# Embedding lookup, pairwise field attention with softmax, and a three-layer MLP

A Trainium2 kernel in raw Bass, and a series of changes to it. Each change is traced through the code, then its result is given.

The batch of 1024 is worked in 8 tiles of 128 samples, each of 16 iterations of 8 rows, with one hand-written instruction stream per engine. GpSimd gathers 33 embedding rows per sample, the tensor engine transposes them, and the scalar engine copies them into one of two slots of `fields`, where 16 wrapped columns let the vector engine form all 528 field pairs as shifted products in `inner`. The tensor engine multiplies `inner` by the attention weights into `main_psum`, the scalar engine applies ReLU into `fm`, and `score` accumulates scores into `scores_psum`. While the next tile is under way, the softmax of the previous tile is computed, split into high and low parts, transposed, and multiplied with field data reloaded from DRAM. Counting semaphores such as `main_done`, `relu_done` and `fields_copied` order the engines, and a three-layer tower runs at the end.

## The inputs

The reference program's inputs, by name, type and shape:

~~~text
r_gnn_feature: float32 [1024, 128]
ids: int32 [1024, 33]
tbl_0: float32 [1250, 128]
tbl_1: float32 [1000, 128]
tbl_2: float32 [125000, 128]
tbl_3: float32 [1250, 128]
tbl_4: float32 [1000, 128]
tbl_5: float32 [1250, 128]
tbl_6: float32 [1000, 128]
tbl_7: float32 [1000, 128]
tbl_8: float32 [12500, 128]
tbl_9: float32 [1000, 128]
tbl_10: float32 [1250, 128]
tbl_11: float32 [1000, 128]
tbl_12: float32 [1250, 128]
tbl_13: float32 [1250, 128]
tbl_14: float32 [1250, 128]
tbl_15: float32 [1000, 128]
tbl_16: float32 [1250, 128]
tbl_17: float32 [1250, 128]
tbl_18: float32 [12500, 128]
tbl_19: float32 [1000, 128]
tbl_20: float32 [1250, 128]
tbl_21: float32 [1000, 128]
tbl_22: float32 [1000, 128]
tbl_23: float32 [12500, 128]
tbl_24: float32 [1250, 128]
tbl_25: float32 [1250, 128]
tbl_26: float32 [12500, 128]
tbl_27: float32 [12500, 128]
tbl_28: float32 [1000, 128]
tbl_29: float32 [1000, 128]
tbl_30: float32 [1000, 128]
tbl_31: float32 [12500, 128]
tbl_32: float32 [12500, 128]
W_top1: float32 [384, 512]
b_top1: float32 [512]
W_top2: float32 [512, 256]
b_top2: float32 [256]
W_top3: float32 [256, 1]
L0_rec_attn_W: float32 [128, 128]
L0_rec_attn_b: float32 [128]
~~~

## The kernel

This version passes the check below.

~~~python
import concourse.bass as bass
from concourse import mybir
from contextlib import ExitStack
BATCH, FIELDS, DIM, GNN = 1024, 33, 128, 128
VOCAB = [1250, 1000, 125000, 1250, 1000, 1250, 1000, 1000, 12500, 1000, 1250, 1000, 1250, 1250, 1250, 1000, 1250,
         1250, 12500, 1000, 1250, 1000, 1000, 12500, 1250, 1250, 12500, 12500, 1000, 1000, 1000, 12500, 12500]
HIDDEN1, HIDDEN2 = 512, 256
def dlrm_tower_kernel(nc, gnn_t, ids, tables, w_top1, b_top1, w_top2, b_top2, w_top3, attn_w_t, attn_b, out):
    fp32, fp32r, int32, uint32 = mybir.dt.float32, mybir.dt.float32r, mybir.dt.int32, mybir.dt.uint32
    ALU, ACT, AX = mybir.AluOpType, mybir.ActivationFunctionType, mybir.AxisListType
    P = 128
    TILES = BATCH // P
    SHIFTS = (FIELDS - 1) // 2
    PAIRS = SHIFTS * FIELDS
    HALF = PAIRS // 2
    WRAPPED = FIELDS + SHIFTS
    GROUPS, QUADS = 4, P // 4
    ITERS = QUADS // 2
    ROWS = 2 * GROUPS
    UNITS = ROWS // 2
    FINAL = 16
    FSTEPS = P // FINAL
    CHUNK = FINAL // 2
    EVEN = FIELDS + 1
    PARTS = 3 * FIELDS
    TGROUPS = (FIELDS + 3) // 4
    SPLIT = UNITS - 1
    LOW_PART_STEPS = 3
    LOW_FIELDS = FIELDS // LOW_PART_STEPS
    STEP_SLOTS = 8
    U_WEIGHTS, U_FINAL, U_NEXT = 2, 3, 12
    U_LOOKUPS = 11
    FINAL_AFTER = (5, 7)
    GATHERS = FIELDS // U_LOOKUPS
    SPLIT = UNITS // 2
    FULL = UNITS - SPLIT
    LOW_PART_STEPS = 3
    LOW_FIELDS = FIELDS // LOW_PART_STEPS
    STEP_SLOTS = 6
    assert GATHERS * U_LOOKUPS == FIELDS and U_NEXT + 1 + LOW_PART_STEPS == ITERS and U_FINAL + FSTEPS + 1 == U_NEXT
    low_scratch = nc.dram_tensor("low_scratch", (BATCH, FIELDS, DIM), fp32).ap()
    raw_scratch = nc.dram_tensor("raw_scratch", (BATCH, FIELDS, DIM), fp32).ap()
    with ExitStack() as ctx:
        def sb(name, shape, dt=fp32):
            return ctx.enter_context(nc.sbuf_tensor(name, shape, dt))
        def sem(name):
            return ctx.enter_context(nc.semaphore(name))
        index = sb("index", [P, FIELDS], int32)
        rows = sb("rows", [P, FIELDS, DIM])
        low = sb("low", [P, 2, LOW_FIELDS, DIM])
        fields = sb("fields", [P, 2, P, WRAPPED])
        inner = sb("inner", [P, UNITS, 2, PAIRS])
        inner_high = sb("inner_high", [P, SPLIT, 2, PAIRS], fp32r)
        inner_low = sb("inner_low", [P, SPLIT, 2, PAIRS], fp32r)
        fm = sb("fm", [P, 2, GROUPS, PAIRS])
        gnn = sb("gnn", [P, BATCH])
        gnn_col = sb("gnn_col", [P, 2, GROUPS, QUADS])
        zeros = sb("zeros", [P, GROUPS])
        weights = sb("weights", [P, FIELDS * (WRAPPED + 1)])
        weight_parts = sb("weight_parts", [P, FIELDS, PARTS], fp32r)
        weights_t = sb("weights_t", [P, EVEN, P], fp32r)
        field_parts = sb("field_parts", [P, 2, CHUNK, DIM], fp32r)
        weighted = sb("weighted", [P, FINAL, FIELDS])
        attn_out = sb("attn_out", [P, BATCH])
        ident = sb("ident", [P, P])
        attn_w = sb("attn_w", [P, GNN])
        attn_w_high = sb("attn_w_high", [P, GNN], fp32r)
        attn_w_low = sb("attn_w_low", [P, GNN], fp32r)
        attn_bias = sb("attn_bias", [P, 1])
        w1 = sb("w1", [P, 3, HIDDEN1])
        w2 = sb("w2", [P, HIDDEN1 // P, HIDDEN2])
        w3 = sb("w3", [P, HIDDEN2 // P])
        b1 = sb("b1", [P, HIDDEN1 // P])
        b2 = sb("b2", [P, HIDDEN2 // P])
        neg_max = sb("neg_max", [P, 2])
        total = sb("total", [P, 3])
        result = sb("result", [1, BATCH])
        h1 = fields[:, :, :, :].rearrange("p a b f -> p (a b f)")[:, 0:4 * BATCH].rearrange("p (m b) -> p m b", m=4)
        h2 = rows[:, :, :].rearrange("p f d -> p (f d)")[:, 0:2 * BATCH].rearrange("p (m b) -> p m b", m=2)
        main_psum = ctx.enter_context(nc.psum_tensor("main_psum", [P, 2, 2, 512], fp32))
        scores_psum = ctx.enter_context(nc.psum_tensor("scores_psum", [P, 2, 512], fp32))
        side_psum = ctx.enter_context(nc.psum_tensor("side_psum", [P, 2, 512], fp32))
        index_loaded = sem("index_loaded")
        consts_loaded = sem("consts_loaded")
        tower_loaded = sem("tower_loaded")
        gathered = sem("gathered")
        first_gathered = [sem(f"first_gathered{third}") for third in range(LOW_PART_STEPS)]
        raw_stored = sem("raw_stored")
        low_stored = [sem(f"low_stored{half}") for half in range(2)]
        LOW_STORES = (2 * 16, 16)
        parts_loaded = [sem(f"parts_loaded{c}") for c in range(2)]
        last_parts_loaded = [sem(f"last_parts_loaded{c}") for c in range(STEP_SLOTS)]
        stored = sem("stored")
        ident_zeroed = sem("ident_zeroed")
        ident_made = sem("ident_made")
        buffers_cleared = sem("buffers_cleared")
        full_ready = sem("full_ready")
        staged = sem("staged")
        high_made = sem("high_made")
        split_ready = sem("split_ready")
        attn_w_split = sem("attn_w_split")
        main_done = sem("main_done")
        relu_done = sem("relu_done")
        gnn_col_cleared = sem("gnn_col_cleared")
        gnn_col_ready = sem("gnn_col_ready")
        scored = sem("scored")
        max_ready = sem("max_ready")
        neg_max_ready = sem("neg_max_ready")
        exp_done = sem("exp_done")
        softmax_step = sem("softmax_step")
        parts_ready = sem("parts_ready")
        weights_filled = sem("weights_filled")
        weights_copied = sem("weights_copied")
        final_filled = sem("final_filled")
        final_multiplied = sem("final_multiplied")
        final_summed = sem("final_summed")
        ONE = 1
        fields_filled = sem("fields_filled")
        fields_copied = sem("fields_copied")
        fields_wrapped = sem("fields_wrapped")
        low_masked = sem("low_masked")
        low_made = sem("low_made")
        w1_summed = sem("w1_summed")
        layer_filled = sem("layer_filled")
        layer_copied = sem("layer_copied")
        waits_passed = sem("waits_passed")
        SOFTMAX_STEPS = 4
        TOWER_COLUMNS = [slice(0, BATCH // 2), slice(BATCH // 2, BATCH - P), slice(BATCH - P, BATCH)]
        TOWER_JOBS = [(cols, layer, m) for cols in TOWER_COLUMNS
                      for layer, outputs in enumerate((HIDDEN1 // P, HIDDEN2 // P, 1)) for m in range(outputs)]
        TOWER_LAST = len(TOWER_JOBS) * 2 // 3
        TOWER_EARLY = HIDDEN1 // P
        step_banks = (side_psum, scores_psum)
        def last_slot(slot):
            if slot < 2:
                return field_parts[:, slot, :, :]
            buffer, at = ((inner_high, slot - 2) if slot < 4 else (inner_low, slot - 4))
            flat = buffer[:, :, :, :].rearrange("p u r q -> p (u r q)")
            return flat[:, CHUNK * DIM * at:CHUNK * DIM * (at + 1)].rearrange("p (b d) -> p b d", d=DIM)
        def wait(eng, semaphore, value):
            if not isinstance(value, int) or value > 0:
                eng.wait_ge(semaphore, value)
        def wait_apart(eng, *waits):
            for semaphore, value in waits:
                eng.wait_ge(semaphore, value)
                eng.sem_inc(waits_passed, 1)
        block = ctx.enter_context(nc.Block())
        @block.sync
        def _(sp):
            def load_index(T):
                sp.dma_start(index[:, :], ids[bass.ts(T, P), :]).then_inc(index_loaded, 16)
            def load_parts(T):
                wait_apart(sp, (raw_stored, 16 * (T + 1)),
                           *((low_stored[half], LOW_STORES[half] * (T + 1)) for half in range(2)))
                with sp.Fori(0, FSTEPS) as k:
                    sp.wait_ge(final_filled, FSTEPS * T + k + ONE)
                    for c in range(2):
                        for part, source in enumerate((raw_scratch, low_scratch, raw_scratch)):
                            src = source[bass.ds(P * T + FINAL * k + CHUNK * c, CHUNK), :, :]
                            dst = field_parts[part * FIELDS:(part + 1) * FIELDS, c, :, :].bitcast(fp32)
                            sp.dma_start(dst, src.rearrange("b j d -> j b d")).then_inc(parts_loaded[c], 16)
            def store_rows(T):
                if isinstance(T, int) and T == 0:
                    for landed in first_gathered:
                        sp.wait_ge(landed, 16 * LOW_FIELDS)
                else:
                    sp.wait_ge(gathered, 16 * FIELDS * T)
                sp.dma_start(raw_scratch[bass.ts(T, P), :, :], rows[:, :, :]).then_inc(raw_stored, 16)
                for third in range(LOW_PART_STEPS):
                    n = LOW_PART_STEPS * T + third
                    wait_apart(sp, (low_made, n + 1))
                    dst = low_scratch[bass.ts(T, P), LOW_FIELDS * third:LOW_FIELDS * (third + 1), :]
                    sp.dma_start(dst, low[:, third % 2, :, :]).then_inc(low_stored[third % 2], 16)
            def tile(T, has_prev, has_next):
                if has_next:
                    load_index(T + 1)
                if has_prev:
                    load_parts(T - 1)
                if has_next:
                    store_rows(T + 1)
            load_index(0)
            sp.dma_start(attn_w[:, :], attn_w_t).then_inc(consts_loaded, 16)
            sp.dma_start(attn_bias[:, :], attn_b).then_inc(consts_loaded, 16)
            sp.dma_start(gnn[:, :], gnn_t).then_inc(consts_loaded, 16)
            sp.dma_start(w1[:, :, :], w_top1.rearrange("(k p) n -> p k n", p=P)).then_inc(tower_loaded, 16)
            sp.dma_start(w2[:, :, :], w_top2.rearrange("(k p) n -> p k n", p=P)).then_inc(tower_loaded, 16)
            sp.dma_start(w3[:, :], w_top3).then_inc(tower_loaded, 16)
            sp.dma_start(b1[:, :], b_top1).then_inc(tower_loaded, 16)
            sp.dma_start(b2[:, :], b_top2).then_inc(tower_loaded, 16)
            store_rows(0)
            tile(0, False, True)
            with sp.Fori(1, TILES - 1) as T:
                tile(T, True, True)
            tile(TILES - 1, True, False)
            T = TILES - 1
            sp.wait_ge(raw_stored, 16 * TILES)
            for half in range(2):
                sp.wait_ge(low_stored[half], LOW_STORES[half] * TILES)
            sp.wait_ge(main_done, 2 * BATCH)
            sp.wait_ge(final_filled, FSTEPS * T + ONE)
            for chunk in range(2 * FSTEPS):
                slot = chunk % STEP_SLOTS
                if chunk >= STEP_SLOTS:
                    sp.wait_ge(final_filled, FSTEPS * T + (chunk - STEP_SLOTS) // 2 + 1 + ONE)
                for part, source in enumerate((raw_scratch, low_scratch, raw_scratch)):
                    src = source[P * T + CHUNK * chunk:P * T + CHUNK * (chunk + 1), :, :]
                    dst = last_slot(slot)[part * FIELDS:(part + 1) * FIELDS, :, :].bitcast(fp32)
                    sp.dma_start(dst, src.rearrange("b j d -> j b d")).then_inc(last_parts_loaded[slot], 16)
            sp.wait_ge(layer_copied, len(TOWER_JOBS))
            sp.dma_start(out.rearrange("b o -> o b"), result[:, :]).then_inc(stored, 16)
            sp.wait_ge(stored, 16)
        @block.gpsimd
        def _(pool):
            def gather(T, f):
                if f == 0:
                    wait(pool, index_loaded, 16 * (T + 1))
                    if not (isinstance(T, int) and T == 0):
                        wait_apart(pool, (fields_filled, TGROUPS * T), (raw_stored, 16 * T),
                                   (low_made, LOW_PART_STEPS * T))
                nc.gpsimd.indirect_dma_start(
                    out=rows[:, f, :], out_offset=None, in_=tables[f],
                    in_offset=bass.IndirectOffsetOnAxis(ap=index[:, f:f + 1], axis=0)).then_inc(
                        first_gathered[f // LOW_FIELDS] if isinstance(T, int) and T == 0 else gathered, 16)
            def set_column(T, u, s, first=False):
                t = 2 * u + s
                before = QUADS - 2 + s if first else t - 2
                if not first or not (isinstance(T, int) and T == 0):
                    wait_apart(pool, (scored, 2 * (ITERS * T + u) + s - 1))
                nc.gpsimd.tensor_copy(gnn_col[:, s, :, bass.ds(before, 1)].rearrange("p g o -> p (g o)"),
                                      zeros[:, :]).then_inc(gnn_col_cleared, 1)
                nc.gpsimd.tensor_copy(gnn_col[:, s, :, bass.ds(t, 1)].rearrange("p g o -> p (g o)"),
                                      gnn[:, bass.ts(T, P)].rearrange("p (g t) -> p g t", g=GROUPS)
                                      [:, :, bass.ds(t, 1)].rearrange("p g o -> p (g o)")).then_inc(gnn_col_ready, 1)
            def tile(T, has_next):
                for u in range(U_LOOKUPS):
                    for s in range(2):
                        set_column(T, u, s, u == 0)
                    if has_next:
                        for f in range(GATHERS * u, GATHERS * (u + 1)):
                            gather(T + 1, f)
                with pool.Fori(U_LOOKUPS, ITERS) as u:
                    for s in range(2):
                        set_column(T, u, s)
            for f in range(FIELDS):
                gather(0, f)
            nc.gpsimd.memset(ident[:, :], 0.0).then_inc(ident_zeroed, 1)
            nc.gpsimd.memset(zeros[:, :], 0.0)
            nc.gpsimd.memset(gnn_col[:, :, :, :], 0.0).then_inc(ident_zeroed, 1)
            pool.wait_ge(ident_zeroed, 2)
            nc.gpsimd.affine_select(out=ident[:, :], in_=ident[:, :], compare_op=ALU.not_equal, fill=1.0, base=0,
                                    pattern=[[-1, P]], channel_multiplier=1).then_inc(ident_made, 1)
            pool.wait_ge(consts_loaded, 48)
            tile(0, True)
            with pool.Fori(1, TILES - 1) as T:
                tile(T, True)
            tile(TILES - 1, False)
        @block.vector
        def _(dve):
            def wrap_fields(T):
                dve.wait_ge(fields_copied, TGROUPS * (T + 1))
                f = fields[:, bass.ds(T % 2, 1), :, :].rearrange("p o b f -> p (o b) f")
                nc.vector.tensor_copy(f[:, :, FIELDS:WRAPPED], f[:, :, 0:SHIFTS]).then_inc(fields_wrapped, 1)
                dve.wait_ge(fields_wrapped, T + 1)
            def product(T, u, n):
                t = 2 * u + n // 2
                it = ITERS * T + u
                if not (isinstance(it, int) and it == 0):
                    if n % 2 == 0:
                        dve.wait_ge(main_done, 2 * (ROWS * (it - 1) + 2 * (n + 1)))
                    else:
                        dve.wait_ge(split_ready, SPLIT * (it - 1) + n // 2 + 1)
                start = (T % 2) * (P * WRAPPED) + (GROUPS // 2 * (n % 2) * QUADS + t) * WRAPPED
                row = 2 * P * WRAPPED
                left = bass.AP(fields, start, [[row, P], [QUADS * WRAPPED, 2], [0, SHIFTS], [1, FIELDS]])
                right = bass.AP(fields, start + 1, [[row, P], [QUADS * WRAPPED, 2], [1, SHIFTS], [1, FIELDS]])
                nc.vector.tensor_tensor(inner[:, n, :, :].rearrange("p r (k i) -> p r k i", k=SHIFTS), left, right,
                                        ALU.mult).then_inc(staged if n % 2 else full_ready, 1)
            def remainder(T, u, n):
                it = ITERS * T + u
                dve.wait_ge(high_made, SPLIT * it + n // 2 + 1)
                nc.vector.tensor_tensor(inner_low[:, n // 2, :, :], inner[:, n, :, :],
                                        inner_high[:, n // 2, :, :].bitcast(fp32), ALU.subtract).then_inc(split_ready, 1)
            def iteration(T, u, after=None, between={}, first=None):
                if first:
                    first()
                for n in range(UNITS):
                    if n % 2 == 0:
                        product(T, u, n)
                    else:
                        remainder(T, u, n)
                        if after:
                            product(*after, n)
                    if n in between:
                        between[n]()
            def make_low(T, third):
                n = LOW_PART_STEPS * T + third
                part = rows[:, LOW_FIELDS * third:LOW_FIELDS * (third + 1), :]
                to = low[:, third % 2, :, :]
                wait(dve, low_stored[third % 2], LOW_STORES[third % 2] * T + (16 if third == 2 else 0))
                nc.vector.tensor_scalar(to.bitcast(uint32), part.bitcast(uint32), 0xFFFFF000, None,
                                        ALU.bitwise_and).then_inc(low_masked, 1)
                dve.wait_ge(low_masked, n + 1)
                nc.vector.tensor_tensor(to, part, to, ALU.subtract).then_inc(low_made, 1)
            square = weights[:, 0:FIELDS * WRAPPED].rearrange("p (i j) -> p i j", j=WRAPPED)
            def softmax_max(T):
                dve.wait_ge(scored, QUADS * (T + 1))
                nc.vector.tensor_reduce(neg_max[:, 0:1], scores_psum[:, :, 0:HALF], AX.XY, ALU.max).then_inc(max_ready, 1)
                dve.wait_ge(max_ready, T + 1)
                nc.vector.tensor_scalar(neg_max[:, 1:2], neg_max[:, 0:1], -1.0, None, ALU.mult).then_inc(neg_max_ready, 1)
            def softmax_norm(T):
                dve.wait_ge(exp_done, T + 1)
                nc.vector.reciprocal(total[:, 1:2], total[:, 0:1]).then_inc(softmax_step, 1)
                dve.wait_ge(softmax_step, SOFTMAX_STEPS * T + 1)
                nc.vector.tensor_scalar(total[:, 2:3], total[:, 1:2], 100.0, None, ALU.mult).then_inc(softmax_step, 1)
                nc.vector.tensor_copy(square[:, SHIFTS + 1:FIELDS, 0:SHIFTS],
                                      square[:, SHIFTS + 1:FIELDS, FIELDS:WRAPPED]).then_inc(softmax_step, 1)
            def softmax_high(T):
                dve.wait_ge(softmax_step, SOFTMAX_STEPS * T + 3)
                nc.vector.tensor_scalar(
                    weight_parts[:, :, 0:2 * FIELDS].rearrange("p i (c j) -> p i c j", c=2),
                    square[:, :, None, 0:FIELDS].to_broadcast([P, FIELDS, 2, FIELDS]),
                    total[:, 2:3], None, ALU.mult).then_inc(softmax_step, 1)
            def softmax_low(T):
                dve.wait_ge(softmax_step, SOFTMAX_STEPS * T + 4)
                nc.vector.scalar_tensor_tensor(
                    weight_parts[:, :, 2 * FIELDS:PARTS], square[:, :, 0:FIELDS], total[:, 2:3],
                    weight_parts[:, :, 0:FIELDS].bitcast(fp32), ALU.mult, ALU.subtract).then_inc(parts_ready, 1)
            def final(T, k, banks=side_psum):
                step = FSTEPS * T + k
                dve.wait_ge(final_filled, step + 1 + ONE)
                dve.wait_ge(final_summed, step + ONE)
                f = fields[:, bass.ds(T % 2, 1), bass.ds(FINAL * k, FINAL), 0:FIELDS].rearrange(
                    "p o (c b) f -> p (o c) b f", c=2)
                nc.vector.tensor_tensor(
                    weighted[:, :, :].rearrange("p (c b) f -> p c b f", c=2),
                    banks[:, :, 0:CHUNK * EVEN].rearrange("p c (b f) -> p c b f", f=EVEN)[:, :, :, 0:FIELDS],
                    f, ALU.mult).then_inc(final_multiplied, 1)
                dve.wait_ge(final_multiplied, step + 1 + ONE)
                nc.vector.tensor_reduce(attn_out[:, bass.ds(P * T + FINAL * k, FINAL)], weighted[:, :, :], AX.X,
                                        ALU.add).then_inc(final_summed, 1)
            def tile(T, has_prev, has_next):
                if has_prev:
                    iteration(T, 0, (T, 1), {2: lambda: softmax_max(T - 1), 3: lambda: softmax_norm(T - 1)})
                    iteration(T, 1, (T, 2), {1: lambda: softmax_high(T - 1), 3: lambda: softmax_low(T - 1)})
                else:
                    iteration(T, 0, (T, 1))
                    iteration(T, 1, (T, 2))
                iteration(T, 2, (T, 3))
                iteration(T, U_FINAL, (T, U_FINAL + 1))
                iteration(T, U_FINAL + 1, (T, U_FINAL + 2))
                with dve.Fori(U_FINAL + 2, U_NEXT) as u:
                    iteration(T, u, (T, u + 1), first=(lambda: final(T - 1, u - (U_FINAL + 2))) if has_prev else None)
                if has_prev:
                    wait_apart(dve, (weights_filled, TGROUPS * T))
                if has_next:
                    wait_apart(dve, (gathered, 16 * FIELDS * (T + 1)))
                iteration(T, U_NEXT, (T, U_NEXT + 1), {3: lambda: make_low(T + 1, 0)} if has_next else {},
                          first=(lambda: final(T - 1, FSTEPS - 1)) if has_prev else None)
                for third in (1, 2):
                    u = U_NEXT + third
                    iteration(T, u, (T, u + 1), {0: lambda: make_low(T + 1, third)} if has_next else {})
                if has_next:
                    iteration(T, ITERS - 1, (T + 1, 0), {0: lambda: wrap_fields(T + 1)})
                else:
                    iteration(T, ITERS - 1)
            dve.sem_inc(final_multiplied, ONE)
            dve.sem_inc(final_summed, ONE)
            nc.vector.memset(weights[:, :], 0.0)
            nc.vector.memset(weights_t[:, :, :].bitcast(fp32), 0.0).then_inc(buffers_cleared, 1)
            dve.wait_ge(consts_loaded, 48)
            nc.vector.tensor_copy(attn_w_high[:, :], attn_w[:, :]).then_inc(attn_w_split, 1)
            dve.wait_ge(attn_w_split, 1)
            nc.vector.tensor_tensor(attn_w_low[:, :], attn_w[:, :], attn_w_high[:, :].bitcast(fp32),
                                    ALU.subtract).then_inc(attn_w_split, 1)
            dve.wait_ge(tower_loaded, 80)
            nc.vector.tensor_tensor(w1[:, 0, :], w1[:, 0, :], w1[:, 2, :], ALU.add).then_inc(w1_summed, 1)
            for third in range(LOW_PART_STEPS):
                dve.wait_ge(first_gathered[third], 16 * LOW_FIELDS)
                if third == LOW_PART_STEPS - 1:
                    wrap_fields(0)
                    for n in (1, 3):
                        product(0, 0, n)
                make_low(0, third)
            tile(0, False, True)
            with dve.Fori(1, TILES - 1) as T:
                tile(T, True, True)
            tile(TILES - 1, True, False)
            softmax_max(TILES - 1)
            softmax_norm(TILES - 1)
            softmax_high(TILES - 1)
            softmax_low(TILES - 1)
            for k in range(FSTEPS):
                final(TILES - 1, k, step_banks[k % 2])
        @block.scalar
        def _(act):
            def relu(T, u, b):
                n = P * T + ROWS * u + b
                s, g = b // GROUPS, b % GROUPS
                if g == 0:
                    wait(act, scored, 2 * (ITERS * T + u) + s - 1)
                if b // 2 % 2 == 0:
                    act.wait_ge(main_done, 2 * (n + 1))
                    nc.scalar.activation(fm[:, s, g, :].rearrange("p (c h) -> p c h", c=2),
                                         main_psum[:, b % 2, :, 0:HALF], ACT.Relu,
                                         bias=attn_bias[:, 0:1]).then_inc(relu_done, 2)
                    return
                for c in range(2):
                    act.wait_ge(main_done, 2 * n + c + 1)
                    nc.scalar.activation(fm[:, s, g, c * HALF:(c + 1) * HALF], main_psum[:, b % 2, c, 0:HALF],
                                         ACT.Relu, bias=attn_bias[:, 0:1]).then_inc(relu_done, 1)
            def exponentials(T):
                act.wait_ge(neg_max_ready, T + 1)
                at = weights[:, :].rearrange("p (i w) -> p w i", w=WRAPPED + 1)[:, 1:1 + SHIFTS, :]
                nc.scalar.activation(at.rearrange("p (c k) i -> p c k i", c=2),
                                     scores_psum[:, :, 0:HALF].rearrange("p c (k i) -> p c k i", i=FIELDS),
                                     ACT.Exp, bias=neg_max[:, 1:2], accum_out=total[:, 0:1]).then_inc(exp_done, 1)
            def copy_weights(T, m):
                n = min(4, FIELDS - 4 * m)
                act.wait_ge(weights_filled, TGROUPS * T + m + 1)
                nc.scalar.activation(weights_t[0:PARTS, 4 * m:4 * m + n, :],
                                     side_psum[0:PARTS, m % 2, 0:n * P].rearrange("p (i b) -> p i b", b=P),
                                     ACT.Copy).then_inc(weights_copied, 1)
            def copy_fields(T, m):
                n = min(4, FIELDS - 4 * m)
                act.wait_ge(fields_filled, TGROUPS * T + m + 1)
                f = fields[:, bass.ds(T % 2, 1), :, 4 * m:4 * m + n].rearrange("p o b f -> p f (o b)")
                nc.scalar.activation(f, side_psum[:, m % 2, 0:n * P].rearrange("p (f b) -> p f b", b=P),
                                     ACT.Copy).then_inc(fields_copied, 1)
            def high(T, u, n):
                it = ITERS * T + u
                act.wait_ge(staged, SPLIT * it + n // 2 + 1)
                if not (isinstance(it, int) and it == 0):
                    act.wait_ge(main_done, 2 * (ROWS * (it - 1) + 2 * (n + 1)))
                nc.scalar.activation(inner_high[:, n // 2, :, :], inner[:, n, :, :], ACT.Copy).then_inc(high_made, 1)
            def iteration(T, u, after=None, also=None):
                for b in range(ROWS):
                    relu(T, u, b)
                    if after and b % 4 == 3:
                        high(*after, b // 2)
                    if also:
                        also(b)
                if also:
                    also(ROWS)
            def tile(T, has_prev, has_next):
                def after_scores(b):
                    if b == 2:
                        exponentials(T - 1)
                iteration(T, 0, (T, 1), after_scores if has_prev else None)
                iteration(T, 1, (T, 2))
                iteration(T, U_WEIGHTS, (T, U_WEIGHTS + 1), (lambda m: copy_weights(T - 1, m)) if has_prev else None)
                with act.Fori(U_FINAL, U_NEXT) as u:
                    iteration(T, u, (T, u + 1))
                if has_prev:
                    act.wait_ge(final_multiplied, FSTEPS * T + ONE)
                iteration(T, U_NEXT, (T, U_NEXT + 1), (lambda m: copy_fields(T + 1, m)) if has_next else None)
                with act.Fori(U_NEXT + 1, ITERS - 1) as u:
                    iteration(T, u, (T, u + 1))
                iteration(T, ITERS - 1, (T + 1, 0) if has_next else None)
            def tower(job):
                cols, layer, m = TOWER_JOBS[job]
                width = cols.stop - cols.start
                act.wait_ge(layer_filled, job + 1)
                if layer == 2:
                    nc.scalar.activation(result[0:1, cols], main_psum[0:1, job % 2, 0, 0:width],
                                         ACT.Copy).then_inc(layer_copied, 1)
                else:
                    to, bias = ((h1, b1), (h2, b2))[layer]
                    nc.scalar.activation(to[:, m, cols], main_psum[:, job % 2, 0, 0:width], ACT.Relu,
                                         bias=bias[:, m:m + 1]).then_inc(layer_copied, 1)
            for m in range(TGROUPS):
                copy_fields(0, m)
            act.wait_ge(consts_loaded, 48)
            act.wait_ge(buffers_cleared, 1)
            for n in (1, 3):
                high(0, 0, n)
            tile(0, False, True)
            with act.Fori(1, TILES - 1) as T:
                tile(T, True, True)
            tile(TILES - 1, True, False)
            exponentials(TILES - 1)
            act.wait_ge(tower_loaded, 80)
            for job in range(TOWER_EARLY):
                tower(job)
            for m in range(TGROUPS):
                copy_weights(TILES - 1, m)
            for job in range(TOWER_EARLY, len(TOWER_JOBS)):
                tower(job)
        @block.tensor
        def _(pe):
            def main(T, u, b):
                n = P * T + ROWS * u + b
                unit, row = b // 2, b % 2
                if row == 0:
                    it = ITERS * T + u
                    if unit % 2 == 0:
                        pe.wait_ge(full_ready, FULL * it + unit // 2 + 1)
                    else:
                        pe.wait_ge(split_ready, SPLIT * it + unit // 2 + 1)
                for c in range(2):
                    wait(pe, relu_done, 2 * (n - 2) + c + 1)
                    half = slice(c * HALF, (c + 1) * HALF)
                    if unit % 2 == 0:
                        passes = [(attn_w, inner[:, unit, row, half])]
                    else:
                        high, low_ = inner_high[:, unit // 2, row, half], inner_low[:, unit // 2, row, half]
                        passes = [(attn_w_high, high), (attn_w_low, high), (attn_w_high, low_)]
                    for i, (w, x) in enumerate(passes):
                        last = nc.tensor.matmul(main_psum[:, b % 2, c, 0:HALF], w[:, :], x, start=i == 0,
                                                stop=i == len(passes) - 1)
                    last.then_inc(main_done, 1)
            def score(T, u, s, start=False, stop=False):
                q = 2 * (ITERS * T + u) + s
                pe.wait_ge(relu_done, 2 * GROUPS * (q + 1))
                pe.wait_ge(gnn_col_ready, q + 1)
                if start:
                    wait(pe, exp_done, T)
                for c in range(2):
                    for g in range(GROUPS):
                        last = nc.tensor.matmul(scores_psum[QUADS * g:QUADS * (g + 1), c, 0:HALF], gnn_col[:, s, g, :],
                                                fm[:, s, g, c * HALF:(c + 1) * HALF], start=start, stop=stop)
                last.then_inc(scored, 1)
            def transpose_weights(T, m):
                if m == 0:
                    pe.wait_ge(parts_ready, T + 1)
                    pe.wait_ge(fields_copied, TGROUPS * (TILES if isinstance(T, int) else T + 2))
                elif m >= 2:
                    pe.wait_ge(weights_copied, TGROUPS * T + m - 1)
                for i in range(4 * m, min(4 * m + 4, FIELDS)):
                    last = nc.tensor.transpose(side_psum[0:PARTS, m % 2, (i - 4 * m) * P:(i - 4 * m + 1) * P],
                                               weight_parts[:, i, :].bitcast(fp32), ident[:, :])
                last.then_inc(weights_filled, 1)
            def transpose_fields(T, m):
                if m == 0:
                    if not (isinstance(T, int) and T == 0):
                        pe.wait_ge(gathered, 16 * FIELDS * T)
                    if not (isinstance(T, int) and T <= 1):
                        pe.wait_ge(final_multiplied, FSTEPS * (T - 1) + ONE)
                    else:
                        wait(pe, fields_copied, TGROUPS * T)
                elif m >= 2:
                    pe.wait_ge(fields_copied, TGROUPS * T + m - 1)
                for f in range(4 * m, min(4 * m + 4, FIELDS)):
                    if isinstance(T, int) and T == 0 and f % LOW_FIELDS == 0:
                        pe.wait_ge(first_gathered[f // LOW_FIELDS], 16 * LOW_FIELDS)
                    last = nc.tensor.transpose(side_psum[:, m % 2, (f - 4 * m) * P:(f - 4 * m + 1) * P],
                                               rows[:, f, :], ident[:, :])
                last.then_inc(fields_filled, 1)
            def final(T, k, c):
                step = FSTEPS * T + k
                if c == 0:
                    pe.wait_ge(weights_copied, TGROUPS * (T + 1))
                    pe.wait_ge(final_multiplied, step + ONE)
                pe.wait_ge(parts_loaded[c], 48 * (step + 1))
                for b in range(CHUNK):
                    at = weights_t[0:PARTS, :, bass.ds(FINAL * k + CHUNK * c + b, 1)].rearrange("p i o -> p (i o)")
                    last = nc.tensor.matmul(side_psum[:, c, EVEN * b:EVEN * (b + 1)],
                                            field_parts[0:PARTS, c, b, :], at, start=True, stop=True)
                if c == 1:
                    last.then_inc(final_filled, 1)
            def last_final(k):
                step = FSTEPS * (TILES - 1) + k
                pe.wait_ge(final_multiplied, step - 1 + ONE)
                for c in range(2):
                    chunk = 2 * k + c
                    pe.wait_ge(last_parts_loaded[chunk % STEP_SLOTS], 48 * (chunk // STEP_SLOTS + 1))
                    for b in range(CHUNK):
                        last = nc.tensor.matmul(step_banks[k % 2][:, c, EVEN * b:EVEN * (b + 1)],
                                                last_slot(chunk % STEP_SLOTS)[0:PARTS, b, :],
                                                weights_t[0:PARTS, :, CHUNK * chunk + b], start=True, stop=True)
                last.then_inc(final_filled, 1)
            def iteration(T, u, before=None, also=None, step=None):
                for b in range(ROWS):
                    main(T, u, b)
                    if b == 1 and before:
                        score(*before, 1, stop=isinstance(u, int) and u == 0)
                    if b == GROUPS + 1:
                        score(T, u, 0, start=isinstance(u, int) and u == 0)
                    if also:
                        also(b)
                    if b in FINAL_AFTER and step is not None:
                        final(T - 1, step, FINAL_AFTER.index(b))
                if also:
                    also(ROWS)
            def tile(T, has_prev, has_next):
                iteration(T, 0, (T - 1, ITERS - 1) if has_prev else None)
                iteration(T, 1, (T, 0))
                iteration(T, U_WEIGHTS, (T, U_WEIGHTS - 1), (lambda m: transpose_weights(T - 1, m)) if has_prev else None)
                with pe.Fori(U_FINAL, U_FINAL + FSTEPS) as u:
                    iteration(T, u, (T, u - 1), step=u - U_FINAL if has_prev else None)
                for u in range(U_FINAL + FSTEPS, U_NEXT):
                    iteration(T, u, (T, u - 1))
                iteration(T, U_NEXT, (T, U_NEXT - 1), (lambda m: transpose_fields(T + 1, m)) if has_next else None)
                with pe.Fori(U_NEXT + 1, ITERS) as u:
                    iteration(T, u, (T, u - 1))
            pe.sem_inc(final_filled, ONE)
            pe.wait_ge(ident_made, 1)
            for m in range(TGROUPS):
                transpose_fields(0, m)
            pe.wait_ge(consts_loaded, 48)
            pe.wait_ge(attn_w_split, 2)
            tile(0, False, True)
            with pe.Fori(1, TILES - 1) as T:
                tile(T, True, True)
            tile(TILES - 1, True, False)
            score(TILES - 1, ITERS - 1, 1, stop=True)
            def tower(job):
                cols, layer, m = TOWER_JOBS[job]
                if layer == 0:
                    terms = [(w1[:, 0, m * P:(m + 1) * P], gnn[:, cols]), (w1[:, 1, m * P:(m + 1) * P], attn_out[:, cols])]
                elif layer == 1:
                    terms = [(w2[:, k, m * P:(m + 1) * P], h1[:, k, cols]) for k in range(HIDDEN1 // P)]
                else:
                    terms = [(w3[:, k:k + 1], h2[:, k, cols]) for k in range(HIDDEN2 // P)]
                if layer > 0 and m == 0:
                    pe.wait_ge(layer_copied, job)
                else:
                    wait(pe, layer_copied, job - 1)
                outputs = 1 if layer == 2 else P
                for i, (w, x) in enumerate(terms):
                    last = nc.tensor.matmul(main_psum[0:outputs, job % 2, 0, 0:cols.stop - cols.start], w, x,
                                            start=i == 0, stop=i == len(terms) - 1)
                last.then_inc(layer_filled, 1)
            pe.wait_ge(tower_loaded, 80)
            pe.wait_ge(w1_summed, 1)
            pe.wait_ge(relu_done, 2 * BATCH)
            pe.wait_ge(final_summed, FSTEPS * (TILES - 1) + ONE)
            for job in range(TOWER_EARLY):
                tower(job)
            for m in range(TGROUPS):
                transpose_weights(TILES - 1, m)
            pe.wait_ge(weights_copied, TGROUPS * TILES)
            job = TOWER_EARLY
            for k in range(FSTEPS):
                last_final(k)
                if job < TOWER_LAST:
                    tower(job)
                    job += 1
            for job in range(job, TOWER_LAST):
                tower(job)
            pe.wait_ge(final_summed, FSTEPS * TILES + ONE)
            for job in range(TOWER_LAST, len(TOWER_JOBS)):
                tower(job)
def kernel(**inputs):
    import numpy as np
    import concourse.bacc as bacc
    from concourse.bass_utils import run_bass_kernel_spmd
    nc = bacc.Bacc("TRN2", target_bir_lowering=False, num_devices=1)
    arrays = {}
    def dram(name, array):
        array = np.ascontiguousarray(array)
        arrays[name] = array
        return nc.dram_tensor(name, array.shape, mybir.dt.from_np(array.dtype), kind="ExternalInput").ap()
    def columns(vector):
        return np.asarray(vector).reshape(-1, 128).T
    out = nc.dram_tensor("out", (BATCH, 1), mybir.dt.float32, kind="ExternalOutput").ap()
    dlrm_tower_kernel(
        nc,
        gnn_t=dram("gnn_t", np.asarray(inputs["r_gnn_feature"]).T),
        ids=dram("ids", inputs["ids"]),
        tables=[dram(f"tbl_{f}", inputs[f"tbl_{f}"]) for f in range(FIELDS)],
        w_top1=dram("w_top1", inputs["W_top1"]),
        b_top1=dram("b_top1", columns(inputs["b_top1"])),
        w_top2=dram("w_top2", inputs["W_top2"]),
        b_top2=dram("b_top2", columns(inputs["b_top2"])),
        w_top3=dram("w_top3", columns(inputs["W_top3"])),
        attn_w_t=dram("attn_w_t", np.asarray(inputs["L0_rec_attn_W"]).T),
        attn_b=dram("attn_b", np.asarray(inputs["L0_rec_attn_b"]).reshape(-1, 1)),
        out=out)
    got = run_bass_kernel_spmd(nc, [arrays], core_ids=[0])
    return got.results[0]["out"]
~~~

## The check

Each version is built for the chip and then run in the instruction-level simulator with its race detector on. The run must end, and the outputs must be finite and agree with the reference within bounds. A version can fail by a data race (a PSUM bank conflict among them), a semaphore race, a deadlock, NaN or inf, wrong values, a read of memory that it has not written, or a refusal by the build. The simulator fills memory that was never written with NaN and refuses most reads of bytes that still belong to an earlier tile.

## Change 1, to the kernel above

~~~diff
--- before.py
+++ after.py
@@ -73,7 +73,7 @@
         b1 = sb("b1", [P, HIDDEN1 // P])
         b2 = sb("b2", [P, HIDDEN2 // P])
         neg_max = sb("neg_max", [P, 2])
-        total = sb("total", [P, 3])
+        total = sb("total", [P, 2])
         result = sb("result", [1, BATCH])
         h1 = fields[:, :, :, :].rearrange("p a b f -> p (a b f)")[:, 0:4 * BATCH].rearrange("p (m b) -> p m b", m=4)
         h2 = rows[:, :, :].rearrange("p f d -> p (f d)")[:, 0:2 * BATCH].rearrange("p (m b) -> p m b", m=2)
@@ -311,20 +311,20 @@
                 dve.wait_ge(exp_done, T + 1)
                 nc.vector.reciprocal(total[:, 1:2], total[:, 0:1]).then_inc(softmax_step, 1)
                 dve.wait_ge(softmax_step, SOFTMAX_STEPS * T + 1)
-                nc.vector.tensor_scalar(total[:, 2:3], total[:, 1:2], 100.0, None, ALU.mult).then_inc(softmax_step, 1)
+                nc.vector.tensor_scalar(weights[:, 0:FIELDS * WRAPPED], weights[:, 0:FIELDS * WRAPPED], total[:, 1:2],
+                                        100.0, ALU.mult, ALU.mult).then_inc(softmax_step, 1)
+                dve.wait_ge(softmax_step, SOFTMAX_STEPS * T + 2)
                 nc.vector.tensor_copy(square[:, SHIFTS + 1:FIELDS, 0:SHIFTS],
                                       square[:, SHIFTS + 1:FIELDS, FIELDS:WRAPPED]).then_inc(softmax_step, 1)
             def softmax_high(T):
                 dve.wait_ge(softmax_step, SOFTMAX_STEPS * T + 3)
-                nc.vector.tensor_scalar(
+                nc.vector.tensor_copy(
                     weight_parts[:, :, 0:2 * FIELDS].rearrange("p i (c j) -> p i c j", c=2),
-                    square[:, :, None, 0:FIELDS].to_broadcast([P, FIELDS, 2, FIELDS]),
-                    total[:, 2:3], None, ALU.mult).then_inc(softmax_step, 1)
+                    square[:, :, None, 0:FIELDS].to_broadcast([P, FIELDS, 2, FIELDS])).then_inc(softmax_step, 1)
             def softmax_low(T):
                 dve.wait_ge(softmax_step, SOFTMAX_STEPS * T + 4)
-                nc.vector.scalar_tensor_tensor(
-                    weight_parts[:, :, 2 * FIELDS:PARTS], square[:, :, 0:FIELDS], total[:, 2:3],
-                    weight_parts[:, :, 0:FIELDS].bitcast(fp32), ALU.mult, ALU.subtract).then_inc(parts_ready, 1)
+                nc.vector.tensor_tensor(weight_parts[:, :, 2 * FIELDS:PARTS], square[:, :, 0:FIELDS],
+                                        weight_parts[:, :, 0:FIELDS].bitcast(fp32), ALU.subtract).then_inc(parts_ready, 1)
             def final(T, k, banks=side_psum):
                 step = FSTEPS * T + k
                 dve.wait_ge(final_filled, step + 1 + ONE)
@@ -341,7 +341,7 @@
             def tile(T, has_prev, has_next):
                 if has_prev:
                     iteration(T, 0, (T, 1), {2: lambda: softmax_max(T - 1), 3: lambda: softmax_norm(T - 1)})
-                    iteration(T, 1, (T, 2), {1: lambda: softmax_high(T - 1), 3: lambda: softmax_low(T - 1)})
+                    iteration(T, 1, (T, 2), {0: lambda: softmax_high(T - 1), 3: lambda: softmax_low(T - 1)})
                 else:
                     iteration(T, 0, (T, 1))
                     iteration(T, 1, (T, 2))
@@ -358,9 +358,9 @@
                           first=(lambda: final(T - 1, FSTEPS - 1)) if has_prev else None)
                 for third in (1, 2):
                     u = U_NEXT + third
-                    iteration(T, u, (T, u + 1), {0: lambda: make_low(T + 1, third)} if has_next else {})
+                    iteration(T, u, (T, u + 1), {1: lambda: make_low(T + 1, third)} if has_next else {})
                 if has_next:
-                    iteration(T, ITERS - 1, (T + 1, 0), {0: lambda: wrap_fields(T + 1)})
+                    iteration(T, ITERS - 1, (T + 1, 0), {1: lambda: wrap_fields(T + 1)})
                 else:
                     iteration(T, ITERS - 1)
             dve.sem_inc(final_multiplied, ONE)
~~~

The change scales `weights` in place by `total[:, 1:2]` and 100, turns `softmax_high` and `softmax_low` into a copy and a subtraction, and moves `softmax_high`, two `make_low` calls and `wrap_fields` between units. Two things are to be checked: whether `wrap_fields(T + 1)` writes the wrapped columns of `fields` before `product(T + 1, 0, 1)` reads them, and whether the `softmax_step` waits order the in-place scaling before its readers.

In `iteration`, unit 1 issues `remainder(T, u, n)`, then `product(*after, n)`, and only then tests `if n in between:`. The last iteration of a tile passes `(T + 1, 0)` and `{1: lambda: wrap_fields(T + 1)}`, so `product(T + 1, 0, 1)` is queued ahead of `wrap_fields(T + 1)`. Its `right` pattern begins at `start + 1` with steps `[1, SHIFTS], [1, FIELDS]`, which covers columns 1 to 1 + 15 + 32 = 48 of a 49-column row. In tile 0 the slot read is 1. There `copy_fields(1, m)` supplies columns 0 to 32, `wrap_fields(1)` supplies 33 to 48, and `wrap_fields(0)` filled slot 0. The multiply therefore reads sixteen columns of `fields` before their writer is issued.

`softmax_step` rises by four per tile: reciprocal, in-place scaling, `square` copy, `softmax_high`. The scaling waits for `SOFTMAX_STEPS * T + 1`, the copy for `+ 2`, `softmax_high` for `+ 3` and `softmax_low` for `+ 4`. The scaling is ordered before its readers, and these steps first appear in tile 1, after the faulty read of tile 0.

Verdict: it reads memory that it has not written, or goes out of bounds.

Result: the version read memory that it had not written, or went out of bounds.

~~~text
RuntimeError: Attempt to read data for sbuf tensor fields (id: 9) accessed memory that's partially uninitialized
~~~

## Change 2, to the kernel above

~~~diff
--- before.py
+++ after.py
@@ -73,7 +73,7 @@
         b1 = sb("b1", [P, HIDDEN1 // P])
         b2 = sb("b2", [P, HIDDEN2 // P])
         neg_max = sb("neg_max", [P, 2])
-        total = sb("total", [P, 3])
+        total = sb("total", [P, 2])
         result = sb("result", [1, BATCH])
         h1 = fields[:, :, :, :].rearrange("p a b f -> p (a b f)")[:, 0:4 * BATCH].rearrange("p (m b) -> p m b", m=4)
         h2 = rows[:, :, :].rearrange("p f d -> p (f d)")[:, 0:2 * BATCH].rearrange("p (m b) -> p m b", m=2)
@@ -266,7 +266,7 @@
                 it = ITERS * T + u
                 if not (isinstance(it, int) and it == 0):
                     if n % 2 == 0:
-                        dve.wait_ge(main_done, 2 * (ROWS * (it - 1) + 2 * (n + 1)))
+                        dve.wait_ge(main_done, ROWS * (it - 1) + 2 * (n + 1))
                     else:
                         dve.wait_ge(split_ready, SPLIT * (it - 1) + n // 2 + 1)
                 start = (T % 2) * (P * WRAPPED) + (GROUPS // 2 * (n % 2) * QUADS + t) * WRAPPED
@@ -280,7 +280,8 @@
                 dve.wait_ge(high_made, SPLIT * it + n // 2 + 1)
                 nc.vector.tensor_tensor(inner_low[:, n // 2, :, :], inner[:, n, :, :],
                                         inner_high[:, n // 2, :, :].bitcast(fp32), ALU.subtract).then_inc(split_ready, 1)
-            def iteration(T, u, after=None, between={}, first=None):
+            def iteration(T, u, after=None, between=(), first=None):
+                steps = dict(enumerate(between))
                 if first:
                     first()
                 for n in range(UNITS):
@@ -311,20 +312,20 @@
                 dve.wait_ge(exp_done, T + 1)
                 nc.vector.reciprocal(total[:, 1:2], total[:, 0:1]).then_inc(softmax_step, 1)
                 dve.wait_ge(softmax_step, SOFTMAX_STEPS * T + 1)
-                nc.vector.tensor_scalar(total[:, 2:3], total[:, 1:2], 100.0, None, ALU.mult).then_inc(softmax_step, 1)
+                nc.vector.tensor_scalar(weights[:, 0:FIELDS * WRAPPED], weights[:, 0:FIELDS * WRAPPED], total[:, 1:2],
+                                        100.0, ALU.mult, ALU.mult).then_inc(softmax_step, 1)
+                dve.wait_ge(softmax_step, SOFTMAX_STEPS * T + 2)
                 nc.vector.tensor_copy(square[:, SHIFTS + 1:FIELDS, 0:SHIFTS],
                                       square[:, SHIFTS + 1:FIELDS, FIELDS:WRAPPED]).then_inc(softmax_step, 1)
             def softmax_high(T):
                 dve.wait_ge(softmax_step, SOFTMAX_STEPS * T + 3)
-                nc.vector.tensor_scalar(
+                nc.vector.tensor_copy(
                     weight_parts[:, :, 0:2 * FIELDS].rearrange("p i (c j) -> p i c j", c=2),
-                    square[:, :, None, 0:FIELDS].to_broadcast([P, FIELDS, 2, FIELDS]),
-                    total[:, 2:3], None, ALU.mult).then_inc(softmax_step, 1)
+                    square[:, :, None, 0:FIELDS].to_broadcast([P, FIELDS, 2, FIELDS])).then_inc(softmax_step, 1)
             def softmax_low(T):
                 dve.wait_ge(softmax_step, SOFTMAX_STEPS * T + 4)
-                nc.vector.scalar_tensor_tensor(
-                    weight_parts[:, :, 2 * FIELDS:PARTS], square[:, :, 0:FIELDS], total[:, 2:3],
-                    weight_parts[:, :, 0:FIELDS].bitcast(fp32), ALU.mult, ALU.subtract).then_inc(parts_ready, 1)
+                nc.vector.tensor_tensor(weight_parts[:, :, 2 * FIELDS:PARTS], square[:, :, 0:FIELDS],
+                                        weight_parts[:, :, 0:FIELDS].bitcast(fp32), ALU.subtract).then_inc(parts_ready, 1)
             def final(T, k, banks=side_psum):
                 step = FSTEPS * T + k
                 dve.wait_ge(final_filled, step + 1 + ONE)
@@ -341,7 +342,7 @@
             def tile(T, has_prev, has_next):
                 if has_prev:
                     iteration(T, 0, (T, 1), {2: lambda: softmax_max(T - 1), 3: lambda: softmax_norm(T - 1)})
-                    iteration(T, 1, (T, 2), {1: lambda: softmax_high(T - 1), 3: lambda: softmax_low(T - 1)})
+                    iteration(T, 1, (T, 2), {1: lambda: softmax_high(T - 1), 2: lambda: softmax_low(T - 1)})
                 else:
                     iteration(T, 0, (T, 1))
                     iteration(T, 1, (T, 2))
@@ -443,7 +444,7 @@
                     also(ROWS)
             def tile(T, has_prev, has_next):
                 def after_scores(b):
-                    if b == 2:
+                    if b == GROUPS:
                         exponentials(T - 1)
                 iteration(T, 0, (T, 1), after_scores if has_prev else None)
                 iteration(T, 1, (T, 2))
~~~

The change scales `weights` in place, lowers the `main_done` count awaited in `product`, adds a `steps` dict, and moves `softmax_low` earlier and `exponentials` later. Two things are to be checked: whether the `main_done` wait in `product` covers every matmul reading the `inner` unit about to be overwritten, and whether `exponentials` at `b == GROUPS` waits on nothing held behind the `exp_done` wait in `score`.

In `main`, `last.then_inc(main_done, 1)` stands inside `for c in range(2)`, so a row adds 2 and an iteration of 8 rows adds 16. Unit `n` holds rows 2n and 2n + 1, so all its readers in iteration `it - 1` are counted at 16(it - 1) + 4(n + 1). The new wait asks for `ROWS * (it - 1) + 2 * (n + 1)`, half of that. For `product(0, 1, 0)` it asks for 2, which row 0 alone supplies. Row 1's matmuls, reading `inner[:, 0, 1, half]`, supply counts 3 and 4. The earlier `remainder(0, 0, n)` calls wait for `high_made` from `high(0, 0, n)`, which skips its `main_done` wait at `it == 0`. The multiply overwrites both rows of `inner[:, 0, :, :]` while row 1 may still be read: a data race.

`exponentials` follows `relu` of row 4. The tensor queue issues `main` for rows 0 to 5 before the `score` at `b == GROUPS + 1` that waits for `exp_done`, so row 4 is not held behind it. The `steps` dict is built but `between` is still what is consulted.

Verdict: it fails with a data race.

Result: the version failed with a data race.

~~~text
RaceCondition: Single-core race (core 0)
WRITE(inner) without proper synchronization with prior op READ(inner) which is PE instruction #36, but this WRITE is only synchronized with PE instructions through #35.
Prior Instruction I-4501 :  PE Matmult out=[dt.float32@main_psum_set+1024:[[2048, 128], [1, 264]]] in=[dt.float32@inner_set+528:[[4224, 128], [1, 264]], dt.float32@attn_w_set:[[128, 128], [1, 128]]] start_tensor_calc=True stop_tensor_calc=True tile_size=(128, 128) tile_position=(0, 0)  update:S[main_done]++1
Current Instruction I-1290 : DVE TensorTensor wait:S[main_done]>=2 out=[dt.float32@inner_set:[[4224, 128], [1, 1056]]] in=[dt.float32@fields_set+98:[[12544, 128], [1568, 2], [0, 16], [1, 33]], dt.float32@fields_set+99:[[12544, 128], [1568, 2], [1, 16], [1, 33]]] op=AluOpType.mult  update:S[full_ready]++1
~~~

## Change 3, to the kernel above

~~~diff
--- before.py
+++ after.py
@@ -73,7 +73,7 @@
         b1 = sb("b1", [P, HIDDEN1 // P])
         b2 = sb("b2", [P, HIDDEN2 // P])
         neg_max = sb("neg_max", [P, 2])
-        total = sb("total", [P, 3])
+        total = sb("total", [P, 2])
         result = sb("result", [1, BATCH])
         h1 = fields[:, :, :, :].rearrange("p a b f -> p (a b f)")[:, 0:4 * BATCH].rearrange("p (m b) -> p m b", m=4)
         h2 = rows[:, :, :].rearrange("p f d -> p (f d)")[:, 0:2 * BATCH].rearrange("p (m b) -> p m b", m=2)
@@ -311,20 +311,20 @@
                 dve.wait_ge(exp_done, T + 1)
                 nc.vector.reciprocal(total[:, 1:2], total[:, 0:1]).then_inc(softmax_step, 1)
                 dve.wait_ge(softmax_step, SOFTMAX_STEPS * T + 1)
-                nc.vector.tensor_scalar(total[:, 2:3], total[:, 1:2], 100.0, None, ALU.mult).then_inc(softmax_step, 1)
+                nc.vector.tensor_scalar(weights[:, 0:FIELDS * WRAPPED], weights[:, 0:FIELDS * WRAPPED], total[:, 1:2],
+                                        100.0, ALU.mult, ALU.mult).then_inc(softmax_step, 1)
+                dve.wait_ge(softmax_step, SOFTMAX_STEPS * T + 2)
                 nc.vector.tensor_copy(square[:, SHIFTS + 1:FIELDS, 0:SHIFTS],
                                       square[:, SHIFTS + 1:FIELDS, FIELDS:WRAPPED]).then_inc(softmax_step, 1)
             def softmax_high(T):
                 dve.wait_ge(softmax_step, SOFTMAX_STEPS * T + 3)
-                nc.vector.tensor_scalar(
+                nc.vector.tensor_copy(
                     weight_parts[:, :, 0:2 * FIELDS].rearrange("p i (c j) -> p i c j", c=2),
-                    square[:, :, None, 0:FIELDS].to_broadcast([P, FIELDS, 2, FIELDS]),
-                    total[:, 2:3], None, ALU.mult).then_inc(softmax_step, 1)
+                    square[:, :, None, 0:FIELDS].to_broadcast([P, FIELDS, 2, FIELDS])).then_inc(softmax_step, 1)
             def softmax_low(T):
                 dve.wait_ge(softmax_step, SOFTMAX_STEPS * T + 4)
-                nc.vector.scalar_tensor_tensor(
-                    weight_parts[:, :, 2 * FIELDS:PARTS], square[:, :, 0:FIELDS], total[:, 2:3],
-                    weight_parts[:, :, 0:FIELDS].bitcast(fp32), ALU.mult, ALU.subtract).then_inc(parts_ready, 1)
+                nc.vector.tensor_tensor(weight_parts[:, :, 2 * FIELDS:PARTS], square[:, :, 0:FIELDS],
+                                        weight_parts[:, :, 0:FIELDS].bitcast(fp32), ALU.subtract).then_inc(parts_ready, 1)
             def final(T, k, banks=side_psum):
                 step = FSTEPS * T + k
                 dve.wait_ge(final_filled, step + 1 + ONE)
@@ -341,7 +341,7 @@
             def tile(T, has_prev, has_next):
                 if has_prev:
                     iteration(T, 0, (T, 1), {2: lambda: softmax_max(T - 1), 3: lambda: softmax_norm(T - 1)})
-                    iteration(T, 1, (T, 2), {1: lambda: softmax_high(T - 1), 3: lambda: softmax_low(T - 1)})
+                    iteration(T, 1, (T, 2), {1: lambda: softmax_high(T - 1), 2: lambda: softmax_low(T - 1)})
                 else:
                     iteration(T, 0, (T, 1))
                     iteration(T, 1, (T, 2))
@@ -443,7 +443,7 @@
                     also(ROWS)
             def tile(T, has_prev, has_next):
                 def after_scores(b):
-                    if b == 2:
+                    if b == GROUPS:
                         exponentials(T - 1)
                 iteration(T, 0, (T, 1), after_scores if has_prev else None)
                 iteration(T, 1, (T, 2))
~~~

The change normalizes `weights` in place instead of scaling in `softmax_high` and `softmax_low`, runs `softmax_low` one unit earlier, and issues `exponentials` after row `GROUPS`. Two things are to be checked: whether `relu` for row `GROUPS` can finish before `score` passes its `exp_done` wait, and whether the in-place scaling reaches each `weights` entry once per tile, before `square` is copied within itself and into `weight_parts`.

In the tensor queue's `iteration(T, 0, ...)`, `main` runs for rows 0 to 5, with `score(T - 1, 15, 1)` at `b == 1`, before `score(T, 0, 0)` at `b == GROUPS + 1` waits for `exp_done`. `relu` of row 4 needs `scored` at 32T, which the score at `b == 1` completes, and `main_done` for row 4. `exponentials(T - 1)` then needs `softmax_max`, which waits for that same 32T and stands after `product(T, 0, 2)`, the unit feeding rows 4 and 5. All of this precedes the `exp_done` wait, so row 4 finishes and no circle forms.

`exponentials` writes flat offsets 50i + w, with i up to 32 and w from 1 to 16; the largest is 1616, inside the 33 * 49 = 1617 scaled elements. One contiguous pass covers each entry once, and the next `exponentials` rewrites all 528. The earlier tile's copies in rows 17 to 32, columns 0 to 15, are scaled again but replaced by the `square` copy. That copy waits for `softmax_step` `SOFTMAX_STEPS * T + 2`, after the scaling; `softmax_high` waits for `+ 3`.

Verdict: it passes the check.

Result: the version passed the check.

## Change 4, on top of change 3

~~~diff
--- before.py
+++ after.py
@@ -507,10 +507,10 @@
                     for i, (w, x) in enumerate(passes):
                         last = nc.tensor.matmul(main_psum[:, b % 2, c, 0:HALF], w[:, :], x, start=i == 0,
                                                 stop=i == len(passes) - 1)
-                    last.then_inc(main_done, 1)
+                last.then_inc(main_done, 1)
             def score(T, u, s, start=False, stop=False):
                 q = 2 * (ITERS * T + u) + s
-                pe.wait_ge(relu_done, 2 * GROUPS * (q + 1))
+                pe.wait_ge(relu_done, GROUPS * (q + 1))
                 pe.wait_ge(gnn_col_ready, q + 1)
                 if start:
                     wait(pe, exp_done, T)
@@ -531,8 +531,7 @@
                 last.then_inc(weights_filled, 1)
             def transpose_fields(T, m):
                 if m == 0:
-                    if not (isinstance(T, int) and T == 0):
-                        pe.wait_ge(gathered, 16 * FIELDS * T)
+                    pe.wait_ge(gathered, 16 * FIELDS * (T + 1))
                     if not (isinstance(T, int) and T <= 1):
                         pe.wait_ge(final_multiplied, FSTEPS * (T - 1) + ONE)
                     else:
~~~

The change increments `main_done` once per row instead of once per half, halves the `relu_done` count awaited in `score`, and makes `transpose_fields` wait for `gathered` at `16 * FIELDS * (T + 1)` on every tile. Two things are to be checked: whether the gathers that signal `gathered` can reach that count before `transpose_fields` runs, and whether every `main_done` wait matches one increment per row.

`gather(0, f)` increments `first_gathered[f // LOW_FIELDS]`; `gathered` rises only through `gather` calls of later tiles. `transpose_fields(0, 0)` now begins with `pe.wait_ge(gathered, 16 * FIELDS * (T + 1))`, which is 528, while `gathered` is 0. The 33 increments of 16 that make 528 come from `gather(1, f)`. Its first call waits, through `wait_apart`, for `fields_filled` at `TGROUPS * T` = 9. `fields_filled` is 0, and its nine increments stand at the ends of `transpose_fields(0, m)`, on the tensor queue behind the wait for 528. The circle is closed: tensor waits for GpSimd, GpSimd for tensor. `copy_fields(0, 0)` and `wrap_fields(0)` starve with them.

The `main_done` waits do not match one increment per row either. `relu` of row 1 still asks for `2 * (n + 1)` = 4, while `main` of row 3 waits for `relu_done` 3. Rows 0 to 2 give `main_done` 3, and row 0 gives `relu_done` 2, so that pair would lock as well. It lies in `tile(0, False, True)`, which the tensor queue reaches only after `transpose_fields(0, m)`, so the first circle is met first.

Verdict: it deadlocks.

Result: the version deadlocked.

~~~text
DeadlockException: Deadlock detected!
simulate(): machine quiescent with 26 timeline(s) still parked — deadlock:
  core 0 I-1271: parked on SemWait { wait: SyncWait { sync_type: semaphore, id: 143, ant_name: Some("fields_copied"), wait_mode: sem_ge_imm, wait_value: Some(9), wait_reg: None }, receive_overhead_ns: 7 }
  core 0 I-1273: parked on DeviceAcquire { device: Engine { engine: DVE, component: WAIT_STAGE }, role: OTHER, parts: DeviceParts { mask: 65535, mode: 0 } }
  core 0 I-1274: parked on DeviceAcquire { device: Engine { engine: DVE, component: WAIT_STAGE }, role: OTHER, parts: DeviceParts { mask: 65535, mode: 0 } }
  core 0 I-1276: parked on DeviceAcquire { device: Engine { engine: DVE, component: WAIT_STAGE }, role: OTHER, parts: DeviceParts { mask: 65535, mode: 0 } }
[cut]
~~~

## Change 5, on top of change 3

~~~diff
--- before.py
+++ after.py
@@ -37,7 +37,7 @@
     LOW_PART_STEPS = 3
     LOW_FIELDS = FIELDS // LOW_PART_STEPS
     STEP_SLOTS = 6
-    assert GATHERS * U_LOOKUPS == FIELDS and U_NEXT + 1 + LOW_PART_STEPS == ITERS and U_FINAL + FSTEPS + 1 == U_NEXT
+    assert GATHERS * U_LOOKUPS == FIELDS and U_NEXT + 1 + LOW_PART_STEPS == ITERS and U_FINAL + FSTEPS < U_NEXT
     low_scratch = nc.dram_tensor("low_scratch", (BATCH, FIELDS, DIM), fp32).ap()
     raw_scratch = nc.dram_tensor("raw_scratch", (BATCH, FIELDS, DIM), fp32).ap()
     with ExitStack() as ctx:
@@ -280,7 +280,8 @@
                 dve.wait_ge(high_made, SPLIT * it + n // 2 + 1)
                 nc.vector.tensor_tensor(inner_low[:, n // 2, :, :], inner[:, n, :, :],
                                         inner_high[:, n // 2, :, :].bitcast(fp32), ALU.subtract).then_inc(split_ready, 1)
-            def iteration(T, u, after=None, between={}, first=None):
+            def iteration(T, u, after=None, between=(), first=None):
+                steps = dict(enumerate(between))
                 if first:
                     first()
                 for n in range(UNITS):
@@ -290,8 +291,8 @@
                         remainder(T, u, n)
                         if after:
                             product(*after, n)
-                    if n in between:
-                        between[n]()
+                    if steps.get(n):
+                        steps[n]()
             def make_low(T, third):
                 n = LOW_PART_STEPS * T + third
                 part = rows[:, LOW_FIELDS * third:LOW_FIELDS * (third + 1), :]
@@ -339,30 +340,31 @@
                 nc.vector.tensor_reduce(attn_out[:, bass.ds(P * T + FINAL * k, FINAL)], weighted[:, :, :], AX.X,
                                         ALU.add).then_inc(final_summed, 1)
             def tile(T, has_prev, has_next):
+                iteration(T, 0, (T, 1))
                 if has_prev:
-                    iteration(T, 0, (T, 1), {2: lambda: softmax_max(T - 1), 3: lambda: softmax_norm(T - 1)})
-                    iteration(T, 1, (T, 2), {1: lambda: softmax_high(T - 1), 2: lambda: softmax_low(T - 1)})
+                    iteration(T, 1, (T, 2), (lambda: softmax_max(T - 1), lambda: softmax_norm(T - 1),
+                                             lambda: softmax_high(T - 1)))
+                    iteration(T, 2, (T, 3), (lambda: softmax_low(T - 1),))
                 else:
-                    iteration(T, 0, (T, 1))
                     iteration(T, 1, (T, 2))
-                iteration(T, 2, (T, 3))
+                    iteration(T, 2, (T, 3))
                 iteration(T, U_FINAL, (T, U_FINAL + 1))
                 iteration(T, U_FINAL + 1, (T, U_FINAL + 2))
-                with dve.Fori(U_FINAL + 2, U_NEXT) as u:
+                with dve.Fori(U_FINAL + 2, U_NEXT + 1) as u:
                     iteration(T, u, (T, u + 1), first=(lambda: final(T - 1, u - (U_FINAL + 2))) if has_prev else None)
                 if has_prev:
                     wait_apart(dve, (weights_filled, TGROUPS * T))
                 if has_next:
                     wait_apart(dve, (gathered, 16 * FIELDS * (T + 1)))
-                iteration(T, U_NEXT, (T, U_NEXT + 1), {3: lambda: make_low(T + 1, 0)} if has_next else {},
-                          first=(lambda: final(T - 1, FSTEPS - 1)) if has_prev else None)
-                for third in (1, 2):
-                    u = U_NEXT + third
-                    iteration(T, u, (T, u + 1), {0: lambda: make_low(T + 1, third)} if has_next else {})
-                if has_next:
-                    iteration(T, ITERS - 1, (T + 1, 0), {0: lambda: wrap_fields(T + 1)})
-                else:
-                    iteration(T, ITERS - 1)
+                for third in range(LOW_PART_STEPS):
+                    u = U_NEXT + 1 + third
+                    low_step = lambda: make_low(T + 1, third)
+                    if u < ITERS - 1:
+                        iteration(T, u, (T, u + 1), (low_step,) if has_next else ())
+                    elif has_next:
+                        iteration(T, u, (T + 1, 0), (lambda: wrap_fields(T + 1), None, low_step))
+                    else:
+                        iteration(T, u)
             dve.sem_inc(final_multiplied, ONE)
             dve.sem_inc(final_summed, ONE)
             nc.vector.memset(weights[:, :], 0.0)
@@ -398,12 +400,6 @@
                 s, g = b // GROUPS, b % GROUPS
                 if g == 0:
                     wait(act, scored, 2 * (ITERS * T + u) + s - 1)
-                if b // 2 % 2 == 0:
-                    act.wait_ge(main_done, 2 * (n + 1))
-                    nc.scalar.activation(fm[:, s, g, :].rearrange("p (c h) -> p c h", c=2),
-                                         main_psum[:, b % 2, :, 0:HALF], ACT.Relu,
-                                         bias=attn_bias[:, 0:1]).then_inc(relu_done, 2)
-                    return
                 for c in range(2):
                     act.wait_ge(main_done, 2 * n + c + 1)
                     nc.scalar.activation(fm[:, s, g, c * HALF:(c + 1) * HALF], main_psum[:, b % 2, c, 0:HALF],
@@ -577,8 +573,8 @@
                         score(T, u, 0, start=isinstance(u, int) and u == 0)
                     if also:
                         also(b)
-                    if b in FINAL_AFTER and step is not None:
-                        final(T - 1, step, FINAL_AFTER.index(b))
+                    if b % GROUPS == GROUPS - 1 and step is not None:
+                        final(T - 1, step, b // GROUPS)
                 if also:
                     also(ROWS)
             def tile(T, has_prev, has_next):
@@ -622,7 +618,7 @@
                 last.then_inc(layer_filled, 1)
             pe.wait_ge(tower_loaded, 80)
             pe.wait_ge(w1_summed, 1)
-            pe.wait_ge(relu_done, 2 * BATCH)
+            pe.wait_ge(relu_done, BATCH)
             pe.wait_ge(final_summed, FSTEPS * (TILES - 1) + ONE)
             for job in range(TOWER_EARLY):
                 tower(job)
~~~

The change moves the softmax steps, `make_low` and the first PE `final` call of each step to other slots, passes `between` as a tuple, makes every `relu` work per half, and lowers the tower's `relu_done` wait to `BATCH`. Two things are to be checked: whether all `relu` reads of `main_psum` precede the first `tower` matmul, and whether `softmax_max` in iteration 1 is reachable while `score` waits on `exp_done`.

Each `relu` now adds 1 to `relu_done` per half, 2 * 1024 = 2048 over the batch. Ahead of the tower the tensor queue calls `score(TILES - 1, ITERS - 1, 1, stop=True)`, where q = 2 * (16 * 7 + 15) + 1 = 255, and `pe.wait_ge(relu_done, 2 * GROUPS * (q + 1))` asks for 2048. The Trainium skill's page "PSUM — Partial Sum Buffer" says that increments attached to an engine instruction fire on its completion. Every read of `main_psum` by `relu` is finished there, so the later wait for `BATCH` adds nothing and loses nothing.

The tensor queue stops at `exp_done` in iteration 0 after `main` row 5. The vector queue reaches `softmax_max` after `product(T, 1, 0)`, which waits for `main_done` 2 * (128T + 2), rows 0 and 1 of that iteration. Before it, `remainder(T, 0, 3)` needs `high(T, 0, 3)`, issued in the previous tile's last scalar iteration. `scored` reaches 32T at `b == 1`. `exponentials` at row 4 then gets `neg_max_ready`, and `score` is released.

Verdict: it passes the check.

Result: the version passed the check.
